# A change to a kernel

A Trainium2 kernel in Tile for eight cores. Each change is traced through the code before it is run; then its result is given, and at the end why.

## The inputs

From the reference program:

~~~python
kernel_name = 'mk_perceiver_d1_seqx_r2_e246e9'
~~~

The reference program's inputs, by name, type and shape, before any split over the cores:

~~~text
x: bfloat16 [8, 64, 512]
ctx_1024: bfloat16 [8, 1601, 512]
L0_xattn_Wq: bfloat16 [512, 512]
L0_xattn_bq: bfloat16 [512]
L0_xattn_Wk: bfloat16 [512, 512]
L0_xattn_bk: bfloat16 [512]
L0_xattn_Wv: bfloat16 [512, 512]
L0_xattn_bv: bfloat16 [512]
L0_xattn_Wo: bfloat16 [512, 512]
L0_xattn_bo: bfloat16 [512]
L0_attn_Wk: bfloat16 [512, 64]
L0_attn_Wv: bfloat16 [512, 64]
L0_attn_Wq: bfloat16 [8, 512, 64]
L0_attn_Wp: bfloat16 [512, 512]
L0_attn_bp: bfloat16 [512]
L0_ffn_rW: bfloat16 [512, 8]
L0_ffn_rb: bfloat16 [8]
L0_ffn_W1: bfloat16 [8, 512, 2048]
L0_ffn_b1: bfloat16 [8, 2048]
L0_ffn_W2: bfloat16 [8, 2048, 512]
L0_ffn_b2: bfloat16 [8, 512]
L0_ffn_sW1: bfloat16 [2, 512, 2048]
L0_ffn_sb1: bfloat16 [2, 2048]
L0_ffn_sW2: bfloat16 [2, 2048, 512]
L0_ffn_sb2: bfloat16 [2, 512]
~~~

## The kernel

This version passes the check below.

~~~python
import concourse.bass as bass
from concourse import mybir
from concourse.masks import make_identity
F32 = mybir.dt.float32
BF = mybir.dt.bfloat16
ACT = mybir.ActivationFunctionType
ALU = mybir.AluOpType
AX = mybir.AxisListType
CORES = ("core_a", "core_b", "hbm")
PAIR4 = ("core_b", "hbm")
E = 512
NKV = 1601
NT = 13
NEG = -1.0e30
EPS = 1e-5
def input_shard_spec():
    return {
        "x": (CORES, None, None),
        "ctx_1024": (CORES, None, None),
        "L0_ffn_W1": (CORES, None, None),
        "L0_ffn_b1": (CORES, None),
        "L0_ffn_W2": (CORES, None, None),
        "L0_ffn_b2": (CORES, None),
        "L0_ffn_sW1": ("core_a", None, PAIR4),
        "L0_ffn_sb1": ("core_a", PAIR4),
        "L0_ffn_sW2": ("core_a", PAIR4, None),
        "L0_ffn_sb2": ("core_a", None),
    }
def kv_rows(i):
    return 128 if i < 12 else 65
def kernel(tc, ins, outs):
    nc = tc.nc
    out = outs[0]
    g = ins
    pid = nc.vector.partition_id()
    nc.scalar.preload_act_table_set("natural_log_exp_and_others")
    with (
        tc.sbuf_pool(name="const", bufs=1) as cp,
        tc.sbuf_pool(name="wts", bufs=1) as wp,
    ):
        ident = cp.tile([128, 128], BF, name="ident")
        make_identity(nc, ident[:])
        ones = cp.tile([1, 128], BF, name="ones")
        nc.gpsimd.memset(ones[:], 1.0)
        eps = cp.tile([64, 1], F32, name="eps")
        nc.gpsimd.memset(eps[:], EPS)
        x_sb = cp.tile([64, E], BF, name="x_sb")
        ctx = wp.tile([128, NT, E], BF, name="ctx")
        body = g["ctx_1024"][0, 0:1536, :].rearrange("(p n) e -> p n e", n=12)
        def load_nat(name, eng):
            t = wp.tile([128, 4, E], BF, name="nat_" + name)
            eng.dma_start(out=t[:], in_=g[name][:, :].rearrange("(o p) e -> p o e", p=128))
            return t
        nc.scalar.dma_start(out=x_sb[:], in_=g["x"][0, :, :])
        wk = load_nat("L0_xattn_Wk", nc.sync)
        nc.scalar.dma_start(out=ctx[:, 0:2, :], in_=body[:, 0:2, :])
        nc.sync.dma_start(out=ctx[:, 2:4, :], in_=body[:, 2:4, :])
        wq = load_nat("L0_xattn_Wq", nc.scalar)
        wv = load_nat("L0_xattn_Wv", nc.sync)
        for a in range(4, 12, 4):
            nc.sync.dma_start(out=ctx[:, a : a + 4, :], in_=body[:, a : a + 4, :])
        nc.sync.dma_start(out=ctx[0:65, 12, :], in_=g["ctx_1024"][0, 1536:NKV, :])
        wo = load_nat("L0_xattn_Wo", nc.sync)
        def bcast(name, ap, n):
            t = cp.tile([n, E], BF, name=name)
            nc.gpsimd.dma_start(out=t[:], in_=ap.partition_broadcast(n))
            return t
        def row(name, ap):
            t = cp.tile([1, E], BF, name=name)
            nc.gpsimd.dma_start(out=t[:], in_=ap)
            return t
        def cols(name, ap, n):
            t = cp.tile([128, n], BF, name=name)
            nc.gpsimd.dma_start(out=t[:], in_=ap.rearrange("(o p) -> p o", p=128))
            f = cp.tile([128, n], F32, name=name + "f")
            nc.gpsimd.tensor_copy(f[:], t[:])
            return f
        bk = cols("bk", g["L0_xattn_bk"][:], 4)
        bq = cols("bq", g["L0_xattn_bq"][:], 4)
        bvr = row("bvr", g["L0_xattn_bv"][:][None, :])
        bvp = cp.tile([1, 2, 2, 4, 32], BF, name="bvp")
        for f in range(2):
            nc.gpsimd.tensor_copy(
                bvp[:, f], bvr[:].rearrange("p (f g e d) -> p f e g d", f=2, g=4, e=2)[:, f]
            )
        bo = row("bo", g["L0_xattn_bo"][:][None, :])
        bp = row("bp", g["L0_attn_bp"][:][None, :])
        b1 = cols("b1", g["L0_ffn_b1"][0, :], 16)
        sb1 = cols("sb1", g["L0_ffn_sb1"][0, :], 4)
        b2 = bcast("b2", g["L0_ffn_b2"][0, :], 128)
        sb2 = row("sb2", g["L0_ffn_sb2"][0, :][None, :])
        rb = cp.tile([128, 8], BF, name="rb")
        nc.gpsimd.dma_start(out=rb[:], in_=g["L0_ffn_rb"][:].partition_broadcast(128))
        awk = wp.tile([128, 4, 64], BF, name="awk")
        nc.sync.dma_start(out=awk[:], in_=g["L0_attn_Wk"][:, :].rearrange("(k p) d -> p k d", p=128))
        awv = wp.tile([128, 4, 64], BF, name="awv")
        nc.sync.dma_start(out=awv[:], in_=g["L0_attn_Wv"][:, :].rearrange("(k p) d -> p k d", p=128))
        awq = wp.tile([128, 4, 8, 64], BF, name="awq")
        for k in range(4):
            nc.sync.dma_start(
                out=awq[:, k, :, :],
                in_=g["L0_attn_Wq"][:, k * 128 : (k + 1) * 128, :].rearrange("h p d -> p h d"),
            )
        awp = wp.tile([128, 4, E], BF, name="awp")
        nc.sync.dma_start(out=awp[:], in_=g["L0_attn_Wp"][:, :].rearrange("(k p) d -> p k d", p=128))
        rw = wp.tile([128, 4, 8], BF, name="rw")
        nc.sync.dma_start(out=rw[:], in_=g["L0_ffn_rW"][:, :].rearrange("(k p) d -> p k d", p=128))
        sw1 = wp.tile([128, 4, E], BF, name="sw1")
        nc.sync.dma_start(out=sw1[:], in_=g["L0_ffn_sW1"][0, :, :].rearrange("(k p) d -> p k d", p=128))
        sw2 = wp.tile([128, 4, E], BF, name="sw2")
        nc.sync.dma_start(out=sw2[:], in_=g["L0_ffn_sW2"][0, :, :].rearrange("(k p) d -> p k d", p=128))
        w1 = wp.tile([128, 4, 2048], BF, name="w1")
        for k in range(4):
            nc.sync.dma_start(out=w1[:, k, :], in_=g["L0_ffn_W1"][0, k * 128 : (k + 1) * 128, :])
        w2 = wp.tile([128, 16, E], BF, name="w2")
        for k in range(0, 16, 4):
            nc.sync.dma_start(
                out=w2[:, k : k + 4, :],
                in_=g["L0_ffn_W2"][0, k * 128 : (k + 4) * 128, :].rearrange("(k p) d -> p k d", p=128),
            )
        def layernorm(pool, src, outp, tag):
            st = pool.tile([64, 6], F32, name="st_" + tag)
            mv = pool.tile([64, 2], F32, name="mv_" + tag)
            nc.vector.bn_stats(out=st[:], in_=src)
            nc.vector.bn_aggr(out=mv[:], in_=st[:])
            lv = pool.tile([64, 1], F32, name="lv_" + tag)
            nc.scalar.activation(lv[:], mv[:, 1:2], ACT.Ln, bias=eps[:])
            rs = pool.tile([64, 1], F32, name="rs_" + tag)
            nc.scalar.activation(rs[:], lv[:], ACT.Exp, scale=-0.5)
            nm = pool.tile([64, 1], F32, name="nm_" + tag)
            nc.vector.scalar_tensor_tensor(nm[:], mv[:, 0:1], -1.0, rs[:], op0=ALU.mult, op1=ALU.mult)
            nc.vector.tensor_scalar(
                outp[:, 0:256], src[:, 0:256], mv[:, 0:1], rs[:], op0=ALU.subtract, op1=ALU.mult
            )
            nc.scalar.activation(outp[:, 256:512], src[:, 256:512], ACT.Identity, bias=nm[:], scale=rs[:])
        mine = cp.tile([128, 4, 64], BF, name="mine")
        every = cp.tile([128, 8, 4, 64], BF, name="every")
        x2b = cp.tile([64, E], BF, name="x2b")
        x2r = cp.tile([16, 4, E], BF, name="x2r")
        with (
            tc.sbuf_pool(name="xa", bufs=1) as xp,
            tc.sbuf_pool(name="xs", bufs=3) as sp,
            tc.psum_pool(name="pmm", bufs=3) as pm,
        ):
            zero = xp.tile([128, 512], BF, name="zero")
            nc.vector.memset(zero[:], 0.0)
            pw0 = pm.tile([128, 512], F32, name="warm", tag="mm")
            for _ in range(7):
                nc.tensor.matmul(pw0[:], zero[:, 0:128], zero[:], start=True, stop=True)
            flip = [0]
            def evac(dst, src):
                flip[0] += 1
                if flip[0] % 2:
                    nc.vector.tensor_copy(dst, src)
                else:
                    nc.scalar.copy(dst, src)
            def transpose_w(nat, name, perm=False):
                t = xp.tile([128, 4, E], BF, name="T_" + name, tag="T_wq" if name == "wo" else "T_" + name)
                for c in range(4):
                    p = pm.tile([128, E], BF, name="mm_b", tag="mm")
                    for o in range(4):
                        if perm:
                            src = nat[:, o, c].rearrange("p g d -> p (g d)")
                        else:
                            src = nat[:, o, c * 128 : (c + 1) * 128]
                        nc.tensor.transpose(p[:, o * 128 : (o + 1) * 128], src, ident[:])
                    evac(t[:, c, :], p[:])
                return t
            ctxT = xp.tile([128, 4, NT * 128], BF, name="ctxT")
            kT = xp.tile([128, 4, NT * 128], BF, name="kT")
            v = xp.tile([128, NT, 8, 66], BF, name="v")
            nc.vector.memset(v[:, :, :, 64:66], 1.0)
            qbd = xp.tile([128, 4, 256], BF, name="qbd")
            nc.vector.memset(qbd[:], 0.0)
            def ctx_transpose(i):
                r = kv_rows(i)
                p = pm.tile([128, 4, 128], BF, name="mm_c", tag="mm")
                for c in range(4):
                    nc.tensor.transpose(
                        p[:, c, 0:r], ctx[0:r, i, c * 128 : (c + 1) * 128], ident[0:r, 0:r]
                    )
                nc.vector.tensor_copy(ctxT[:, :, i * 128 : i * 128 + r], p[:, :, 0:r])
            def k_part(c, o):
                lo = c * 512
                w = min(512, NKV - lo)
                p = pm.tile([128, 512], F32, name="mm_k", tag="mm")
                for k in range(4):
                    nc.tensor.matmul(
                        p[:, 0:w],
                        wkT[:, k, o * 128 : (o + 1) * 128],
                        ctxT[:, k, lo : lo + w],
                        start=k == 0,
                        stop=k == 3,
                    )
                nc.scalar.activation(kT[:, o, lo : lo + w], p[:, 0:w], ACT.Identity, bias=bk[:, o : o + 1])
            def v_tile(i):
                r = kv_rows(i)
                p = pm.tile([128, 512], F32, name="mm_v", tag="mm")
                for k in range(4):
                    nc.tensor.matmul(
                        p[0:r, :],
                        ctxT[:, k, i * 128 : i * 128 + r],
                        wvT[:, k, :],
                        start=k == 0,
                        stop=k == 3,
                    )
                src = p[0:r, :].rearrange("p (a d) -> p a d", d=64)
                if i % 2:
                    nc.scalar.copy(v[0:r, i, :, 0:64], src)
                else:
                    nc.vector.tensor_copy(v[0:r, i, :, 0:64], src)
            wkT = transpose_w(wk, "wk")
            for i in range(4):
                ctx_transpose(i)
            xln = xp.tile([64, E], BF, name="xln")
            layernorm(xp, x_sb[:], xln[:], "0")
            for o in range(4):
                k_part(0, o)
            wqT = transpose_w(wq, "wq")
            xT = xp.tile([128, 4, 64], BF, name="xT")
            p = pm.tile([128, 4, 64], BF, name="mm_x", tag="mm")
            for c in range(4):
                nc.tensor.transpose(p[:, c, :], xln[:, c * 128 : (c + 1) * 128], ident[0:64, 0:64])
            nc.vector.tensor_copy(xT[:], p[:])
            p = pm.tile([128, 4, 64], F32, name="mm_q", tag="mm")
            for o in range(4):
                for k in range(4):
                    nc.tensor.matmul(
                        p[:, o, :],
                        wqT[:, k, o * 128 : (o + 1) * 128],
                        xT[:, k, :],
                        start=k == 0,
                        stop=k == 3,
                    )
            qb = xp.tile([128, 4, 64], F32, name="qb")
            nc.vector.tensor_tensor(qb[:], p[:], bq[:, :, None].broadcast_to([128, 4, 64]), op=ALU.add)
            for j in range(4):
                nc.vector.tensor_scalar(
                    qbd[32 * j : 32 * j + 32, :, 64 * j : 64 * j + 64],
                    qb[32 * j : 32 * j + 32, :, :],
                    32.0**-0.5,
                    None,
                    op0=ALU.mult,
                )
            wvT = transpose_w(wv, "wv")
            av = pm.tile([128, 2, 512], F32, name="av", tag="av", bufs=1)
            def scores(i):
                r = kv_rows(i)
                s = sp.tile([128, 1024], BF, name="s")
                for hf in range(2):
                    pp = pm.tile([128, 512], F32, name="sc", tag="sc")
                    for gg in range(2):
                        gi = hf * 2 + gg
                        nc.tensor.matmul(
                            pp[0:r, gg * 256 : gg * 256 + 256],
                            kT[:, gi, i * 128 : i * 128 + r],
                            qbd[:, gi, :],
                            start=True,
                            stop=True,
                        )
                    t = sp.tile([128, 512], BF, name="t")
                    if (2 * i + hf) % 5 == 4:
                        nc.scalar.activation(t[0:r], pp[0:r], ACT.Relu, scale=-1.0)
                    else:
                        nc.vector.tensor_scalar(t[0:r], pp[0:r], -1.0, 0.0, op0=ALU.mult, op1=ALU.max)
                    ln = sp.tile([128, 512], F32, name="ln")
                    nc.scalar.activation(ln[0:r], t[0:r], ACT.Ln, bias=1.0)
                    rr = sp.tile([128, 512], BF, name="rr")
                    nc.scalar.activation(rr[0:r], ln[0:r], ACT.Exp, scale=-1.0)
                    nc.vector.scalar_tensor_tensor(
                        s[0:r, hf * 512 : hf * 512 + 512], pp[0:r], 1.0, rr[0:r], op0=ALU.add, op1=ALU.max
                    )
                return s
            def attend(i, s):
                r = kv_rows(i)
                for a in range(8):
                    nc.tensor.matmul(
                        av[:, a // 4, (a % 4) * 65 : (a % 4) * 65 + 65],
                        s[0:r, a * 128 : a * 128 + 128],
                        v[0:r, i, a, 0:65],
                        start=(i == 0 and a % 4 == 0),
                        stop=(i == NT - 1 and a % 4 == 3),
                        skip_group_check=True,
                    )
            wop = xp.tile([128, 4, 4, 4, 32], BF, name="wop")
            for c in range(4):
                nc.gpsimd.tensor_copy(
                    wop[:, :, c],
                    wo[:, :, (c // 2) * 256 : (c // 2) * 256 + 256].rearrange(
                        "p o (g b d) -> p o g b d", g=4, b=2
                    )[:, :, :, c % 2, :],
                )
            for i in range(4, 8):
                ctx_transpose(i)
            LA = 8
            for i in range(NT):
                s = scores(i)
                if i + LA < NT:
                    ctx_transpose(i + LA)
                if i < 12:
                    k_part(i // 4 + 1, i % 4)
                v_tile(i)
                attend(i, s)
                s_last = s
            mask = cp.tile([128, 4, 64], BF, name="mask")
            nc.gpsimd.memset(mask[:], 0.0)
            for h2 in range(2):
                nc.gpsimd.affine_select(
                    out=mask[64 * h2 : 64 * h2 + 64],
                    in_=mask[64 * h2 : 64 * h2 + 64],
                    compare_op=ALU.is_ge,
                    fill=NEG,
                    base=0,
                    pattern=[[0, 4], [-1, 64]],
                    channel_multiplier=1,
                )
            sb2h = cp.tile([1, E], BF, name="sb2h")
            nc.gpsimd.tensor_scalar(sb2h[:], sb2[:], 0.125, None, op0=ALU.mult)
            woT = transpose_w(wop, "wo", perm=True)
            xacc = pm.tile([64, E], F32, name="xacc", tag="mm")
            nc.tensor.matmul(xacc[:], ident[0:64, 0:64], x_sb[:], start=True, stop=False, skip_group_check=True)
            nc.tensor.matmul(xacc[:], ones[:, 0:64], bo[:], start=False, stop=False, skip_group_check=True)
            bvb = xp.tile([128, 4, 64], BF, name="bvb")
            p = pm.tile([128, 4, 64], F32, name="mm_bv", tag="mm")
            bvf = bvp[:].rearrange("p f e g d -> p (f e g d)")
            for c in range(4):
                nc.tensor.matmul(p[:, c, :], bvf[:, c * 128 : c * 128 + 128], ones[:, 0:64], start=True, stop=True)
            nc.vector.tensor_copy(bvb[:], p[:])
            for c in range(4):
                nc.tensor.matmul(
                    xacc[:], bvb[:, c, :], woT[:, c, :], start=False, stop=False, skip_group_check=True
                )
            junk = pm.tile([128, 512], F32, name="junk", tag="sc")
            def fill(w, m, n):
                for _ in range(n):
                    nc.tensor.matmul(
                        junk[0 : w.shape[1], 0 : m.shape[1]], w, m, start=True, stop=True, skip_group_check=True
                    )
            avv = av[:, :, 0:260].rearrange("p b (a d) -> p b a d", d=65)
            fill(s_last[0:65, 0:128], s_last[0:65, 0:512], 8)
            rden = xp.tile([128, 2, 4], F32, name="rden")
            nc.vector.reciprocal(rden[:], avv[:, :, :, 64])
            cn = xp.tile([128, 2, 4, 32], BF, name="cn")
            for h2 in range(2):
                sl = slice(64 * h2, 64 * h2 + 64)
                nc.vector.tensor_tensor(
                    cn[sl],
                    avv[sl, :, :, 32 * h2 : 32 * h2 + 32],
                    rden[sl, :, :, None].broadcast_to([64, 2, 4, 32]),
                    op=ALU.mult,
                )
            cT = xp.tile([128, 2, 128], BF, name="cT")
            p = pm.tile([128, 2, 128], BF, name="mm_ct", tag="mm")
            for hf in range(2):
                nc.tensor.transpose(p[:, hf, :], cn[:, hf, :, :].rearrange("p a d -> p (a d)"), ident[:])
            nc.vector.tensor_copy(cT[:], p[:])
            fill(cn[:, 0].rearrange("p a d -> p (a d)"), woT[:, 0, :], 2)
            for c in range(4):
                nc.tensor.matmul(
                    xacc[:],
                    cT[:, c // 2, (c % 2) * 64 : (c % 2) * 64 + 64],
                    woT[:, c, :],
                    start=False,
                    stop=False,
                    skip_group_check=True,
                )
            fill(cT[:, 1, :], woT[:, 0, :], 10)
            yln = xp.tile([64, E], BF, name="yln")
            layernorm(xp, xacc[:], yln[:], "1")
            yT = xp.tile([128, 4, 64], BF, name="yT")
            p = pm.tile([128, 4, 64], BF, name="p_yt", tag="sc")
            for c in range(4):
                nc.tensor.transpose(p[:, c, :], yln[:, c * 128 : (c + 1) * 128], ident[0:64, 0:64])
            nc.vector.tensor_copy(yT[:], p[:])
            fill(yln[:, 0:128], yln[:], 2)
            pq = [pm.tile([64, 4, 64], F32, name=f"pq{i}", tag="sc") for i in range(2)]
            pk = pm.tile([64, 2, 64], F32, name="pk", tag="mm")
            for k in range(4):
                nc.tensor.matmul(pk[:, 0, :], awk[:, k, :], yT[:, k, :], start=k == 0, stop=k == 3)
            for k in range(4):
                nc.tensor.matmul(pk[:, 1, :], yT[:, k, :], awv[:, k, :], start=k == 0, stop=k == 3)
            for h in range(8):
                for k in range(4):
                    nc.tensor.matmul(
                        pq[h // 4][:, h % 4, :], awq[:, k, h, :], yT[:, k, :], start=k == 0, stop=k == 3
                    )
            pS = pm.tile([128, 4, 64], F32, name="pS", tag="sc")
            nc.tensor.matmul(
                pS[:].rearrange("p a d -> p (a d)"),
                ident[:],
                mask[:].rearrange("p a d -> p (a d)"),
                start=True,
                stop=False,
                skip_group_check=True,
            )
            kv_sb = xp.tile([64, 2, 64], BF, name="kv_sb")
            nc.scalar.copy(kv_sb[:], pk[:])
            q_sb = xp.tile([64, 8, 64], BF, name="q_sb")
            nc.vector.tensor_copy(q_sb[:, 0:4, :], pq[0][:])
            nc.scalar.copy(q_sb[:, 4:8, :], pq[1][:])
            for a in range(4):
                nc.tensor.matmul(
                    pS[:, a, :],
                    q_sb[:, 2 * a : 2 * a + 2, :].rearrange("p a d -> p (a d)"),
                    kv_sb[:, 0, :],
                    start=False,
                    stop=True,
                    skip_group_check=True,
                )
            fill(q_sb[:, 6:8, :].rearrange("p a d -> p (a d)"), awp[0:64, 0, :], 12)
            mx = xp.tile([128, 4], F32, name="mx")
            nc.vector.tensor_reduce(mx[:], pS[:], axis=AX.X, op=ALU.max)
            nmx = xp.tile([128, 4], F32, name="nmx")
            nc.vector.tensor_scalar(nmx[:], mx[:], -(512.0**-0.5), None, op0=ALU.mult)
            ex = xp.tile([128, 4, 64], F32, name="ex")
            sme = xp.tile([128, 4], F32, name="sme")
            for a in range(4):
                nc.scalar.activation(
                    ex[:, a, :],
                    pS[:, a, :],
                    ACT.Exp,
                    bias=nmx[:, a : a + 1],
                    scale=512.0**-0.5,
                    accum_out=sme[:, a : a + 1],
                )
            rse = xp.tile([128, 4], F32, name="rse")
            nc.vector.reciprocal(rse[:], sme[:])
            pb = xp.tile([128, 4, 64], BF, name="pb")
            nc.vector.tensor_tensor(pb[:], ex[:], rse[:, :, None].broadcast_to([128, 4, 64]), op=ALU.mult)
            pT = pm.tile([64, 4, 128], BF, name="pT", tag="sc")
            for a in range(4):
                nc.tensor.transpose(pT[:, a, :], pb[:, a, :], ident[:])
            pT_sb = xp.tile([64, 4, 2, 64], BF, name="pT_sb")
            nc.vector.tensor_copy(pT_sb[:].rearrange("p a b d -> p (a b d)"), pT[:].rearrange("p a d -> p (a d)"))
            fill(pb[:, 2:4, :].rearrange("p a d -> p (a d)"), awp[:, 0, :], 2)
            po = pm.tile([128, 4, 64], F32, name="po", tag="mm")
            for h2 in range(2):
                nc.tensor.matmul(
                    po[64 * h2 : 64 * h2 + 64, :, :],
                    kv_sb[:, 1, :],
                    pT_sb[:, :, h2, :],
                    start=True,
                    stop=True,
                )
            nc.tensor.matmul(xacc[:], ones[:, 0:64], bp[:], start=False, stop=False, skip_group_check=True)
            o_sb = xp.tile([128, 4, 64], BF, name="o_sb")
            nc.vector.tensor_copy(o_sb[:], po[:])
            for a in range(4):
                nc.tensor.matmul(
                    xacc[:], o_sb[:, a, :], awp[:, a, :], start=False, stop=a == 3, skip_group_check=True
                )
            fill(o_sb[:, 2:4, :].rearrange("p a d -> p (a d)"), awp[:, 0, :], 11)
            zln = xp.tile([64, E], BF, name="zln")
            layernorm(xp, xacc[:], zln[:], "2")
            p = pm.tile([128, 4, 64], BF, name="p_zt", tag="mm")
            for c in range(4):
                nc.tensor.transpose(p[:, c, :], zln[:, c * 128 : (c + 1) * 128], ident[0:64, 0:64])
            nc.vector.tensor_copy(mine[:], p[:])
            fill(zln[:, 384:512], zln[:], 14)
            nc.scalar.copy(x2b[:], xacc[:])
            for j in range(4):
                nc.sync.dma_start(out=x2r[:, j, :], in_=x2b[16 * j : 16 * j + 16, :])
        with tc.collective(replica_groups=[list(range(8))], shared_outs=[every[:]], sems=1) as cc:
            (recv,) = cc.sems
            n = cc.remote_dma_broadcast_einops(every[:], mine[:], remote_sem=recv, repeat="R p k t -> S p R k t")
            cc.wait_inc(recv, n, acquire=[every[:]])
        with (
            tc.sbuf_pool(name="fo", bufs=1) as fp,
            tc.sbuf_pool(name="fa", bufs=1) as xp,
            tc.sbuf_pool(name="fs", bufs=2) as sp,
            tc.psum_pool(name="pf", bufs=3) as pm,
        ):
            part = [fp.tile([128, E], BF, name=f"part{j}") for j in range(4)]
            red = [fp.tile([16, E], BF, name=f"red{j}") for j in range(4)]
            fin = [fp.tile([16, E], BF, name=f"fin{j}") for j in range(4)]
            allf = [fp.tile([16, 8, E], BF, name=f"allf{j}") for j in range(4)]
            sw2h = xp.tile([128, 4, E], BF, name="sw2h")
            nc.gpsimd.tensor_scalar(sw2h[:], sw2[:], 0.5, None, op0=ALU.mult)
            hs = xp.tile([128, 4, 4, 8, 16], BF, name="hs")
            for o in range(4):
                p = pm.tile([128, 512], F32, name="p_h", tag="h")
                for k in range(4):
                    nc.tensor.matmul(
                        p[:].rearrange("p (r t) -> p r t", t=64),
                        sw1[:, k, o * 128 : (o + 1) * 128],
                        every[:, :, k, :],
                        start=k == 0,
                        stop=k == 3,
                    )
                nc.scalar.activation(
                    hs[:, o].rearrange("p j r a -> p r j a"),
                    p[:].rearrange("p (r j a) -> p r j a", j=4, a=16),
                    ACT.Gelu,
                    bias=sb1[:, o : o + 1],
                )
            wts = xp.tile([128, 4], F32, name="wts")
            xc = xp.tile([128, 4, 4, 128], BF, name="xc")
            for j in range(4):
                nc.vector.tensor_copy(
                    xc[:, j].rearrange("p k (r t) -> p r k t", t=16), every[:, :, :, 16 * j : 16 * j + 16]
                )
            pgt = pm.tile([128, 4, 8], F32, name="pgt", tag="g", bufs=1)
            for j in range(4):
                for k in range(4):
                    nc.tensor.matmul(pgt[:, j, :], xc[:, j, k, :], rw[:, k, :], start=k == 0, stop=k == 3)
            gt = xp.tile([128, 4, 8], F32, name="gt")
            nc.vector.tensor_tensor(gt[:], pgt[:], rb[:, None, :].broadcast_to([128, 4, 8]), op=ALU.add)
            m8 = xp.tile([128, 4, 8], F32, name="m8")
            for j in range(4):
                nc.vector.max(m8[:, j, :], gt[:, j, :])
            ge = xp.tile([128, 4], F32, name="ge")
            nc.vector.tensor_copy(ge[:, :, None], gt[:, :, bass.ds(pid, 1)])
            sel = xp.tile([128, 4], F32, name="sel")
            nc.vector.tensor_tensor(sel[:], ge[:], m8[:, :, 1], op=ALU.is_ge)
            msum = xp.tile([128, 4], F32, name="msum")
            nc.vector.tensor_tensor(msum[:], m8[:, :, 0], m8[:, :, 1], op=ALU.add)
            dlt = xp.tile([128, 4], F32, name="dlt")
            nc.vector.scalar_tensor_tensor(dlt[:], ge[:], 2.0, msum[:], op0=ALU.mult, op1=ALU.subtract)
            th = xp.tile([128, 4], F32, name="th")
            nc.scalar.activation(th[:], dlt[:], ACT.Tanh, scale=0.5)
            nc.vector.tensor_scalar(th[:], th[:], 0.5, 0.5, op0=ALU.mult, op1=ALU.add)
            nc.vector.tensor_tensor(wts[:], th[:], sel[:], op=ALU.mult)
            h = xp.tile([128, 16, 4, 8, 16], BF, name="h")
            ysh = xp.tile([128, 4, E], F32, name="ysh")
            def hidden(o):
                p = pm.tile([128, 512], F32, name="p_h2", tag="h")
                for k in range(4):
                    nc.tensor.matmul(
                        p[:].rearrange("p (r t) -> p r t", t=64),
                        w1[:, k, o * 128 : (o + 1) * 128],
                        every[:, :, k, :],
                        start=k == 0,
                        stop=k == 3,
                    )
                nc.scalar.activation(
                    h[:, o].rearrange("p j r a -> p r j a"),
                    p[:].rearrange("p (r j a) -> p r j a", j=4, a=16),
                    ACT.Gelu,
                    bias=b1[:, o : o + 1],
                )
            def shared_out(j):
                p1 = pm.tile([128, 512], F32, name="p_s", tag="s", bufs=1)
                nc.tensor.matmul(p1[:], ones[:], sb2h[:], start=True, stop=False)
                for o in range(4):
                    nc.tensor.matmul(
                        p1[:], hs[:, o, j].rearrange("p r a -> p (r a)"), sw2h[:, o, :], start=False, stop=o == 3
                    )
                nc.vector.scalar_tensor_tensor(
                    ysh[:, j, :], b2[:], wts[:, j : j + 1], p1[:], op0=ALU.mult, op1=ALU.add
                )
            for o in range(16):
                hidden(o)
                if o % 4 == 3:
                    shared_out(o // 4)
            for j in range(4):
                p2 = pm.tile([128, 512], F32, name="p_y", tag="y", bufs=2)
                for o in range(16):
                    nc.tensor.matmul(
                        p2[:], h[:, o, j].rearrange("p r a -> p (r a)"), w2[:, o, :], start=o == 0, stop=o == 15
                    )
                nc.vector.scalar_tensor_tensor(
                    part[j][:], p2[:], wts[:, j : j + 1], ysh[:, j, :], op0=ALU.mult, op1=ALU.add
                )
                with tc.collective(
                    replica_groups=[list(range(8))],
                    shared_outs=[red[j][:], allf[j][:]],
                    shared_ins=[part[j][:], fin[j][:]],
                    sems=2,
                ) as cc:
                    r1, r2 = cc.sems
                    n = cc.remote_dma_broadcast_einops(
                        red[j][:], part[j][:], remote_sem=r1, reduce="R (S a) f -> S a f", op=ALU.add
                    )
                    cc.wait_inc(r1, n, acquire=[red[j][:]], acquire_for_writing=[part[j][:]])
                    nc.vector.tensor_tensor(fin[j][:], red[j][:], x2r[:, j, :], op=ALU.add)
                    n = cc.remote_dma_broadcast_einops(
                        allf[j][:], fin[j][:], remote_sem=r2, repeat="R a f -> S a R f"
                    )
                    cc.wait_inc(r2, n, acquire=[allf[j][:]])
                nc.sync.dma_start(
                    out=out[:, 16 * j : 16 * j + 16, :].rearrange("r a f -> a r f"),
                    in_=allf[j][:],
                )
~~~

## The check

Each version is built for the chip and then run in the instruction-level simulator with its race detector on. The run must end, and the outputs must be finite and agree with the reference within bounds. A version can fail by a data race, a semaphore race, a deadlock, NaN or inf, wrong values, a read of memory that it has not written, or a refusal by the build. The simulator fills memory that was never written with NaN and refuses most reads of bytes that still belong to an earlier tile. Tile gives a tile its slot at its first write; tiles of one tag take their slots in the order in which the code first writes them, while other ready work may be reordered; a deadlock over slots is found when the kernel is built. The race detector takes semaphore waits and drains, with what follows from them, as order. Queue order serves between TensorE's matmuls and transposes, except in the row-tile case below; on another engine it does not order a compute instruction's write after an earlier compute instruction's read, whatever the distance. It also counts as data races, when nothing orders them, two engines on one PSUM bank and 32-partition quadrant, reads included; two matmuls from different row tiles of one tiling mode into one bank and quadrant; and two Pool instructions in which different Q7 cores both read or both write the same 16 partitions, the cores being counted from each operand's start partition. A wait on an engine's compute instruction covers its earlier compute instructions. Most reads of SBUF or PSUM bytes last written under another tensor's name are refused, padding included.

## Change 1, to the kernel above

~~~diff
--- before.py
+++ after.py
@@ -142,11 +142,15 @@
             tc.sbuf_pool(name="xs", bufs=3) as sp,
             tc.psum_pool(name="pmm", bufs=3) as pm,
         ):
+            def fill(w, m, n):
+                junk = pm.tile([128, 512], F32, name="junk", tag="sc")
+                for _ in range(n):
+                    nc.tensor.matmul(
+                        junk[0 : w.shape[1], 0 : m.shape[1]], w, m, start=True, stop=True, skip_group_check=True
+                    )
             zero = xp.tile([128, 512], BF, name="zero")
             nc.vector.memset(zero[:], 0.0)
-            pw0 = pm.tile([128, 512], F32, name="warm", tag="mm")
-            for _ in range(7):
-                nc.tensor.matmul(pw0[:], zero[:, 0:128], zero[:], start=True, stop=True)
+            fill(zero[:, 0:128], zero[:], 7)
             flip = [0]
             def evac(dst, src):
                 flip[0] += 1
@@ -205,17 +209,14 @@
                         stop=k == 3,
                     )
                 src = p[0:r, :].rearrange("p (a d) -> p a d", d=64)
-                if i % 2:
-                    nc.scalar.copy(v[0:r, i, :, 0:64], src)
-                else:
-                    nc.vector.tensor_copy(v[0:r, i, :, 0:64], src)
+                nc.vector.tensor_copy(v[0:r, i, :, 0:64], src)
             wkT = transpose_w(wk, "wk")
+            fill(wk[:, 3, 0:128], wk[:, 3, :], 4)
             for i in range(4):
                 ctx_transpose(i)
+            fill(ctx[:, 3, 0:128], ctx[:, 3, :], 4)
             xln = xp.tile([64, E], BF, name="xln")
             layernorm(xp, x_sb[:], xln[:], "0")
-            for o in range(4):
-                k_part(0, o)
             wqT = transpose_w(wq, "wq")
             xT = xp.tile([128, 4, 64], BF, name="xT")
             p = pm.tile([128, 4, 64], BF, name="mm_x", tag="mm")
@@ -242,7 +243,8 @@
                     None,
                     op0=ALU.mult,
                 )
-            wvT = transpose_w(wv, "wv")
+            for o in range(4):
+                k_part(0, o)
             av = pm.tile([128, 2, 512], F32, name="av", tag="av", bufs=1)
             def scores(i):
                 r = kv_rows(i)
@@ -290,11 +292,13 @@
                         "p o (g b d) -> p o g b d", g=4, b=2
                     )[:, :, :, c % 2, :],
                 )
-            for i in range(4, 8):
-                ctx_transpose(i)
             LA = 8
             for i in range(NT):
                 s = scores(i)
+                if i == 0:
+                    wvT = transpose_w(wv, "wv")
+                if i < 4:
+                    ctx_transpose(i + 4)
                 if i + LA < NT:
                     ctx_transpose(i + LA)
                 if i < 12:
@@ -330,12 +334,6 @@
                 nc.tensor.matmul(
                     xacc[:], bvb[:, c, :], woT[:, c, :], start=False, stop=False, skip_group_check=True
                 )
-            junk = pm.tile([128, 512], F32, name="junk", tag="sc")
-            def fill(w, m, n):
-                for _ in range(n):
-                    nc.tensor.matmul(
-                        junk[0 : w.shape[1], 0 : m.shape[1]], w, m, start=True, stop=True, skip_group_check=True
-                    )
             avv = av[:, :, 0:260].rearrange("p b (a d) -> p b a d", d=65)
             fill(s_last[0:65, 0:128], s_last[0:65, 0:512], 8)
             rden = xp.tile([128, 2, 4], F32, name="rden")
~~~

### Trace

1. The hunks, in order.
 - Hunk 1 moves `fill` to the top of the `xa` block. It now makes its own `junk` tile (tag `sc`) on every call, and the `warm` tile (tag `mm`) gives way to `fill(zero[:, 0:128], zero[:], 7)`.
 - Hunk 2 sends every `v_tile` evacuation to VectorE. It adds fills on `wk[:, 3]` and `ctx[:, 3]` and takes `k_part(0, o)` away from its place before `wqT`.
 - Hunk 3 removes the early `wvT = transpose_w(wv, "wv")` and puts the four `k_part(0, o)` calls after `qbd` is built.
 - Hunk 4 removes the loop `for i in range(4, 8): ctx_transpose(i)`. Inside the main loop it adds `wvT` at `i == 0` and `ctx_transpose(i + 4)` for `i < 4`.
 - Hunk 5 removes the old `junk` and `fill` after the `xacc` matmuls.

2. Hunk 1, PSUM space. The pool has `mm` with 3 slots, `sc` with 3 and `av` with one slot of two banks, which makes 3 + 3 + 2 = 8 banks. `junk` is [128, 512] F32, 2048 bytes, one bank. No tag is added, so the total stays at 8, the number of banks per partition.

3. Hunk 1, slots. Does a `junk` per call block the `sc` ring? Each `junk` is only written, so its release depends only on its own matmuls.
 - Before the loop there are three fills (zero, wk, ctx), which take three `sc` slots. `scores(0)` then takes a slot after a fill has finished on the TensorE queue.
 - Late in the block the `sc` order is p_yt, junk, pq0, pq1, pS, junk, pT, junk, junk, junk. pq0 and pq1 are released by the `q_sb` copies, which depend on the pq matmuls and not on pS. The `junk` after pS follows those copies in the code. pT needs a slot from pq or `junk`, both released by then.
 - No cycle appears. The old single `junk` held one slot throughout, so the ring is now less tight.

4. Hunk 1, operands. Stationary widths are 128 and moving widths at most 512, so each fill stays within one bank. `zero` is memset before its fill. `wk[:, 3, :]` is covered by the `load_nat` DMA, and `ctx[:, 3, :]` by the DMA of `ctx[:, 2:4, :]`; both are full 128-partition writes. `wk[:, 3, 0:128]` as stationary is BF16 in SBUF. These close.

5. Hunk 2, the evacuation. `nc.vector.tensor_copy(v[0:r, i, :, 0:64], src)` reads one PSUM tensor and writes SBUF, which is legal for VectorE. The ones in `v[:, :, :, 64:66]` come from the earlier memset. For i = 12, r = 65, and both `attend` and the copy use 0:65. Nothing unsafe.

6. Hunk 3, `k_part(0, o)` moved. It reads `wkT`, `bk` and `ctxT[:, k, 0:512]`. Tiles 0 to 3 of `ctxT` are written by `for i in range(4): ctx_transpose(i)`, still earlier. It writes `kT[:, o, 0:512]` for all four o before `scores(0)`. Closed.

7. Hunk 4, `wvT`. `v_tile(i)` reads `wvT` as a closure name. At i = 0 the assignment stands after `scores(0)` and before `v_tile(0)`. The tag `T_wv` is its own. `T_wo` shares only with `T_wq`, and `wqT` was last read by the `mm_q` matmuls. Closed.

8. Hunk 4, the context transposes. The loop body runs `scores(i)`, then `ctx_transpose(i + 4)` if i < 4, then `ctx_transpose(i + 8)` if i + 8 < 13, then `k_part(i // 4 + 1, i % 4)` if i < 12.
 - Question: are the columns each `k_part` reads already written? `k_part(c, o)` has `lo = c * 512`, `w = min(512, NKV - lo)` and reads `ctxT[:, k, lo : lo + w]`, the whole group of four tiles, for every o.
 - i = 0: tiles written are 0 to 3, then 4 and 8. `k_part(1, 0)` reads columns 512 to 1023, which are tiles 4, 5, 6 and 7. Columns 640 to 1023 have had no write.
 - i = 1: tiles 5 and 9 are added. `k_part(1, 1)` reads tiles 4 to 7, and 6 and 7 (768 to 1023) are unwritten.
 - i = 2: tiles 6 and 10 are added. `k_part(1, 2)` still lacks tile 7 (896 to 1023).
 - i = 3: tiles 7 and 11 are added, and `k_part(1, 3)` is complete.
 - i = 4: tile 12 is added. `k_part(2, 0)` reads tiles 8 to 11, all written by i = 3.
 - i = 8 to 11: `k_part(3, o)` has w = 1601 − 1536 = 65 and reads tile 12, written at i = 4.

9. Could the scheduler rescue the i = 0 read by moving `ctx_transpose(5)` ahead? Dependencies follow the order in which the code records accesses. The matmul of `k_part(1, 0)` reads those columns before the `tensor_copy` of tile 5 writes them, so the pair is a write after a read and the copy is held behind the matmul. The read therefore precedes the write on every schedule.

10. What lies in those bytes? `ctxT` is one tile in pool `xa` with `bufs=1` under its own tag. `const` and `wts` stay open, so `xa` does not take over a closed pool's space. No other write in `xa` names `ctxT`. The slot exists from `ctx_transpose(0)`, but columns 640 to 1023 hold the never-written fill, NaN. `matmul(p[:, 0:w], wkT[...], ctxT[:, k, 512:1024])` takes them as its moving operand, and `kT[:, 0, 640:1024]` would be evacuated from the result. The event is a read of never-written memory; NaN in `kT` is its consequence, which `scores(5)` onward would take up.

11. Hunk 5. Later fills call the early `fill`, whose operands are unchanged. Nothing reads `junk`. Closed.

12. Weighing. Slots, banks, `wvT` and the added fills hold. The fault is certain on every schedule: removing the block that transposed tiles 4 to 7 leaves `k_part(1, 0)` reading tiles 5 to 7 before anything writes them. The check should stop at that read of unwritten `ctxT`; a report worded as NaN is the nearest alternative.

Verdict before the run: it reads memory that it has not written, or goes out of bounds (chance of passing: 2 in 100).

### Result

The version read memory that it had not written, or went out of bounds.

~~~text
concourse.bass_interp.WorkerFailure: Worker process crashed during simulation: 1 (exit code 1), 2 (exit code 1), 3 (exit code 1), 4 (exit code 1), 5 (exit code 1), 6 (exit code 1), 7 (exit code 1), 8 (exit code 1)
Worker 1 raised RuntimeError: Attempt to read data for sbuf tensor ctxT_209 (id: 44) accessed memory that's partially uninitialized
(The other workers' errors are in this exception's `raised`, and on stderr.)
~~~

## Trying a fix

Step 8 found this fault: the message's partially uninitialized `ctxT_209` is `ctxT`, whose tiles 5 to 7 are unwritten when `k_part(1, 0)` reads columns 512 to 1023. The repair tried here writes tiles 4 to 7 before that call, yet keeps them after `scores(0)`.

~~~diff
--- before.py
+++ after.py
@@ -298,6 +298,6 @@
                 if i == 0:
                     wvT = transpose_w(wv, "wv")
-                if i < 4:
-                    ctx_transpose(i + 4)
+                    for t in range(4, 8):
+                        ctx_transpose(t)
                 if i + LA < NT:
                     ctx_transpose(i + LA)
~~~

At i = 0 tiles 4 to 7 are now written before `k_part(1, 0)`, and tiles 8 to 11 are complete by i = 3, before `k_part(2, 0)`. The four transposes take `mm` slots that their own copies release, and no tag is added, so the total stays at 8 banks. What could remain is a second fault that the first one hid, in the per-call `junk` tiles; the slots close on paper, so a pass is likely. Chance of passing: 93 in 100.

The patched version passed the check.

The pass confirms that the read of unwritten `ctxT` is gone and that the build found no deadlock over slots; the patched version was not run on a chip. The patch cures the fault and keeps the rest of change 1. It gives up spreading the transposes of tiles 5 to 7 over trips 1 to 3. Delaying the `k_part(1, o)` calls instead would be another place to mend. The per-call `junk` was not tested alone.

## Why change 1 failed

The deciding rule is the check's own: a plain matmul's read of memory that was not written is refused. In the kernel before the change, `for i in range(4, 8): ctx_transpose(i)` stood ahead of the main loop and filled all the columns that the `k_part(1, o)` calls read.

On a chip the same order would multiply whatever bytes lay in those columns into `kT`, and later scores would use them. The harm follows from the code; it was not run.

The trace in hindsight. The forecast of a read of unwritten memory was right. Steps 8 and 9 decided it: the first traced the trips by hand, the second showed that no schedule could put the late copies ahead of the early read. The result settles step 12's doubt between a refused read and a NaN report: the run ended at the read, before the NaN of step 10 could reach the scores. The slot argument of step 3 is borne out by the failing run as well, which got past the build, where a deadlock over slots is found. The `wvT` order of step 7 is borne out by the patched version, which passed with those lines.

To carry over. When a producer loop is spread over the trips of a consumer loop, work out the full range that each consumer call reads, here four tiles for `k_part(1, 0)`, and check that the code writes all of it ahead of that read, whether in an earlier trip or earlier in the same one.
